# A change to a kernel

A Trainium2 kernel in raw Bass. Each change is traced through the code before it is run; then its result is given, and at the end why.

## The inputs

From the reference program:

~~~python
kernel_name = 'mk_macaron_d1_jaxref_r4_0318c1'
_drawn_inputs = setup_inputs
def setup_inputs(seed: int=0):
    np.random.seed(seed)
    _w = jnp.asarray
    def _L0_attn_setup():
        import jax, jax.numpy as jnp
        import numpy as np
        NUM_HEADS = 16
        ROPE_BASE = 10000.0
        QK_GAIN_INIT = 12.0
        EPS = 1e-06
        ROPE_MASK = jnp.asarray(np.tile([1.0, 0.0], NUM_HEADS // 2), dtype=jnp.float32)
        def _rope_cos_sin(seqlen, head_dim, dtype):
            half = head_dim // 2
            inv_freq = ROPE_BASE ** (-jnp.arange(0, half, dtype=jnp.float32) / half)
            theta = jnp.arange(seqlen, dtype=jnp.float32)[:, None] * inv_freq[None, :]
            return (jnp.cos(theta).astype(dtype), jnp.sin(theta).astype(dtype))
        def _apply_rope(t, cos, sin):
            d2 = t.shape[-1] // 2
            t1, t2 = (t[..., :d2], t[..., d2:])
            c = cos[None, :, None, :]
            s = sin[None, :, None, :]
            return jnp.concatenate([t1 * c - t2 * s, t1 * s + t2 * c], axis=-1)
        def _unit_norm(t):
            return t * jax.lax.rsqrt(jnp.sum(t * t, axis=-1, keepdims=True) + EPS)
        key = jax.random.key(seed)
        k0, k1, k2 = jax.random.split(key, 3)
        B, S, Dm = (2, 512, 512)
        x = jax.random.normal(k0, (B, S, Dm), dtype=jnp.float32)
        w_qkv = jax.random.normal(k1, (Dm, 3 * Dm), dtype=jnp.float32) * Dm ** (-0.5)
        w_out = jax.random.normal(k2, (Dm, Dm), dtype=jnp.float32) * Dm ** (-0.5)
        q_gain = jnp.full((NUM_HEADS,), QK_GAIN_INIT, dtype=jnp.float32)
        return {'x': x, 'w_qkv': w_qkv, 'w_out': w_out, 'q_gain': q_gain}
    _L0_attn_in = _L0_attn_setup()
    def _L0_ffn_setup():
        import jax, jax.numpy as jnp
        import numpy as np
        DIM_IN = 512
        DIM_HIDDEN = 2048
        key = jax.random.key(seed)
        k_x, k_g, k_u, k_d = jax.random.split(key, 4)
        s_in = 1.0 / np.sqrt(DIM_IN)
        s_hid = 1.0 / np.sqrt(DIM_HIDDEN)
        x = jax.random.normal(k_x, (4, 512, DIM_IN), dtype=jnp.float32)
        w_gate = jax.random.uniform(k_g, (DIM_HIDDEN, DIM_IN), jnp.float32, -s_in, s_in)
        w_up = jax.random.uniform(k_u, (DIM_HIDDEN, DIM_IN), jnp.float32, -s_in, s_in)
        w_down = jax.random.uniform(k_d, (DIM_IN, DIM_HIDDEN), jnp.float32, -s_hid, s_hid)
        return {'x': x, 'w_gate': w_gate, 'w_up': w_up, 'w_down': w_down}
    _L0_ffn_in = _L0_ffn_setup()
    _d = {'L0_attn_x': _L0_attn_in['x'], 'L0_attn_w_qkv': _L0_attn_in['w_qkv'], 'L0_attn_w_out': _L0_attn_in['w_out'], 'L0_attn_q_gain': _L0_attn_in['q_gain'], 'L0_ffn_w_gate': _L0_ffn_in['w_gate'], 'L0_ffn_w_up': _L0_ffn_in['w_up'], 'L0_ffn_w_down': _L0_ffn_in['w_down']}
    _x0 = _d['L0_attn_x']
    _d['L0_attn_x'] = jax.random.normal(jax.random.fold_in(jax.random.key(seed), 1), (8, 512, 512), dtype=_x0.dtype)
    del _x0
    return _d
def setup_inputs(seed=0):
    import zlib
    import numpy as np
    out = dict(_drawn_inputs(seed))
    spreads = {'L0_attn_q_gain': (12.0, 0.2)}
    factors = {}
    for name, (base, spread) in spreads.items():
        noise = np.random.default_rng([zlib.crc32(name.encode()), seed]).standard_normal(out[name].shape)
        drawn = base * np.exp(spread * noise) if base else spread * noise
        out[name] = jnp.asarray(drawn.astype(out[name].dtype))
    for name, factor in factors.items():
        out[name] = (out[name] * factor).astype(out[name].dtype)
    return out
~~~

## The kernel

This version passes the check below. Parts that the changes do not touch are left out, as marked.

~~~python
import concourse.bass as bass
from concourse import mybir
from concourse.alu_op_type import AluOpType as ALU
ACT = mybir.ActivationFunctionType
AX_X = mybir.AxisListType.X
RMAX = bass.bass_isa.ReduceOp.max
F32, F16, BF16, I32 = mybir.dt.float32, mybir.dt.float16, mybir.dt.bfloat16, mybir.dt.int32
P = 128
B, S, D, H = 8, 512, 512, 16
HD = D // H
HID = 2048
KC = D // P
TT = S // P
HC = HID // P
HH = H // 2
TH = S // 2
QKV_UNITS = ((1, 2, 2, 3, 2), (1, 2, 2, 3, 3))
GH = 4
# ... lines 19 to 28 left out
def build(nc, x, w_qkv, w_out, q_gain, w_gate, w_up, w_down, rope, out):
    def sb(name, cols, dt):
        return nc.alloc_sbuf_tensor(name, [P, cols], dt)
    WG = sb("WG", 2 * KC * HID, F16)[:, :].rearrange("p (s k n) -> p s k n", s=2, k=KC)
    WU = sb("WU", 2 * KC * HID, F16)[:, :].rearrange("p (s k n) -> p s k n", s=2, k=KC)
    WD = sb("WD", 2 * HC * D, F16)[:, :].rearrange("p (s k n) -> p s k n", s=2, k=HC)
    WQ = sb("WQ", 2 * KC * 3 * D, F16)[:, :].rearrange("p (s k n) -> p s k n", s=2, k=KC)
    WO = sb("WO", 2 * KC * D, F16)[:, :].rearrange("p (s k n) -> p s k n", s=2, k=KC)
    at, place = 0, {}
    for name, words in (("xa", TT * D), ("xt", KC * S), ("ffn", 2 * TH + 2 * TH), ("xn", D), ("qt", HH * S // 2),
                        ("kt", HH * S // 2), ("xb", TT * D), ("v", TT * HH * VW // 2), ("work", 3332),
                        ("yt", S * 2), ("xt2", KC * S)):
# ... lines 41 to 43 left out
    def words(name, first=0, n=None):
        a, size = place[name]
        n = size - first if n is None else n
        assert first + n <= size
        return arena[:, a + first:a + first + n]
    def halves(name, first=0, n=None):
# ... lines 50 to 55 stand in the diff
    QT = halves("qt").rearrange("p (h n) -> p h n", h=HH)
    KT = halves("kt").rearrange("p (h n) -> p h n", h=HH)
    V = halves("v").rearrange("p (t h c) -> p t h c", t=TT, h=HH)
    P32 = words("work", 0, SW)
# ... lines 60 to 67 left out
    fH = [words("ffn", TH * i, TH) for i in range(2)]
    HP = [[halves("ffn", 2 * TH + TH * q + TH // 2 * i, TH // 2) for q in range(2)] for i in range(2)]
    RAW = [arena[:, 2048 * (i + 1):2048 * (i + 2)].rearrange("p (i d) -> p i d", i=4) for i in range(4)]
    WD32 = arena[:, 2048:2048 + HC * D]
    assert place["v"][0] >= 2048 + HC * D and at - KC * 3 * D >= place["work"][0]
    RAWQ = arena[:, at - KC * 3 * D:at].rearrange("p (k n) -> p k n", k=KC)
    WDflat, WQflat = WD.rearrange("p s k n -> p (s k n)").bitcast(F32), WQ.rearrange("p s k n -> p (s k n)").bitcast(F32)
    RAWD = [WDflat[:, HID * i:HID * (i + 1)] for i in range(4)]
    RAWO = WQflat[:, 0:KC * D]
# ... lines 77 to 97 left out
    unscale = sb("unscale", 4, F32)
# ... lines 99 to 109 left out
    carrier = sb("carrier", 3 * TT, F32)
    lnbias = sb("lnbias", 1, F32)
    psum = nc.alloc_psum_tensor("psum", [P, 8 * 512], F32)
    def ps(b, a=0, n=512):
        return psum[:, b * 512 + a:b * 512 + a + n]
    def ps16(b):
        return psum[:, b * 512:(b + 1) * 512].bitcast(F16)
    def turn_bank(u, t):
        return 2 if t % 2 and u != 2 else 3
# ... lines 119 to 122 left out
    names = """c_in raw0 raw1 raw2 raw3 down_in qkv_in out_in c_made wscaled wsent w_tr w_hi w_lo
        dn_tr dn_st gmax_in gmax_all scales wd_hi wd_lo sel_done pro_hi pro_lo dve_pro pool_pro
        x_in0 x_in1 stored0 stored1 x1_done x2_done out_ready var_ready rstd_ready xn_done xt_ps xt_hi xt_lo
# ... lines 126 to 129 left out
    s = {n: nc.alloc_semaphore(n) for n in names.split()}
    def per(eng, it, ahead):
        def wait(name, n, k, batch=0):
            eng.wait_ge(s[name], it * n + (ahead + batch) * n + k)
# ... lines 134 to 152 stand in the diff
        gate, up = ([[(name,) + steps[j]] for name in ("gate", "up")] if j < n else ([], []))
        units = [gate, up, down] if down and down[0][2] == HC else [down, gate, up]
        if 1 <= j <= n:
            units[0] = units[0] + [("gated",) + steps[j - 1]]
            units[1] = units[1] + [("parts",) + steps[j - 1]]
        if down and down[0][2] % HC == HC - 1:
            units[2] = units[2] + [("residual", down[0][1], down[0][2] // HC)]
        if j >= n:
            units = [sum(units, [])]
        return [u for u in units if u]
    def order(fill):
# ... lines 164 to 182 stand in the diff
            point()
        late = {0: [("stats", 0, 2)], 1: [("norm", 0, 2), ("turn", 0, 2), ("stats", 0, 3)],
# ... lines 185 to 195 stand in the diff
        pieces = sum(units, [])
        def some(n=1):
            for _ in range(n):
# ... lines 199 to 201 left out
        o += [("stats", 1, 2), ("stats", 1, 3)]
        some(1)
        for hf in range(2):
            turns = []
            for t in range(TT + 1):
                if t < TT:
                    o.append(("qkv", hf, t))
                o += turns
                turns = []
                if t:
                    o.append(("unit", hf, t - 1))
                if hf == 0 and t == 0:
                    o += [("norm", 1, 2), ("turn", 1, 2), ("norm", 1, 3), ("split", 1, 2)]
                if t < TT:
                    o.append(("qkv out", hf, t))
                else:
                    some(2)
                if t == 0:
                    o += [("y turn", 0, 1)] if hf else []
                    some()
                    o += [] if hf else [("turn", 1, 3), ("split", 1, 3)]
                if t:
                    o.append(("stack", hf, t - 1))
# ... lines 225 to 233 stand in the diff
                if h == GH - 1:
                    o.append(("maxima", hf, 0))
                some()
            o.append(("max rows", hf, 0))
            some()
            for h in range(HH):
                o.append(("scores", hf, h))
                if h:
                    o += [("values", hf, h - 1), ("y out", hf, h - 1)]
                o.append(("exp", hf, h))
                some()
                if h == GH + 1:
                    o.append(("y turn", hf, 0))
                if h < GH:
                    some()
                    o += [("scores max", hf, GH + h), ("row max", hf, GH + h)]
                    if h == GH - 1:
                        o.append(("maxima", hf, 1))
# ... lines 252 to 263 left out
        o += [("out part", 0, 1), ("y turn", 1, 1), ("out part", 0, 2), ("out", 0, 0), ("out residual", 0, 0), ("stats", 2, 0),
              ("out", 0, 1), ("out residual", 0, 1), ("norm", 2, 0), ("out", 0, 2), ("stats", 2, 1),
              ("out part", 0, 3), ("turn", 2, 0), ("norm", 2, 1), ("out residual", 0, 2), ("split", 2, 0),
              ("out", 0, 3), ("turn", 2, 1), ("out residual", 0, 3), ("split", 2, 1), ("stats", 2, 2), ("stats", 2, 3)]
        return o
    def run(stages, fill):
        for name, a, b in order(fill):
            if name in stages:
                stages[name](a, b)
    with nc.Block() as block:
        @block.sync
        def _(sp):
            def half_of(batch, th):
                return batch[th * TH:(th + 1) * TH, :].rearrange("(t p) d -> p t d", p=P)
            sp.dma_start(ropev, rope.rearrange("(t p) c -> p t c", p=P)).then_inc(s["c_in"], 16)
            sp.dma_start(gain[:, 0:H], q_gain.rearrange("(a n) -> a n", a=1).broadcast_to([P, H])).then_inc(s["c_in"], 16)
            for j in range(8):
                w = (w_gate if j < 4 else w_up)[(j % 4) * 512:(j % 4 + 1) * 512, :]
                if j >= 4:
                    sp.wait_ge(s["w_tr"], j - 3)
                sp.dma_start(RAW[j % 4], w.rearrange("(i p) d -> p i d", p=P)).then_inc(s[f"raw{j % 4}"], 16)
                if j >= 4:
                    t = j - 4
                    sp.dma_start(RAWD[t], w_down[t * P:(t + 1) * P, :]).then_inc(s["down_in"], 16)
            sp.dma_start(RAWQ, w_qkv.rearrange("(k p) n -> p k n", p=P)).then_inc(s["qkv_in"], 16)
# ... lines 289 to 304 stand in the diff
        def _(pool):
            n = [0]
            def link(ins):
# ... lines 308 to 315 left out
            for m in (ident, ident16, identb):
                link(nc.gpsimd.affine_select(out=m[:, :], in_=m[:, :], compare_op=ALU.not_equal, fill=1.0,
                                             base=0, pattern=[[-1, P]], channel_multiplier=1))
            link(nc.gpsimd.affine_select(out=maskq[:, :], in_=maskq[:, :], compare_op=ALU.is_ge, fill=MASKED,
                                         base=0, pattern=[[-1, P]], channel_multiplier=1))
            nc.gpsimd.affine_select(out=maskk[:, :], in_=maskk[:, :], compare_op=ALU.is_ge, fill=MASKED,
                                    base=0, pattern=[[1, P]], channel_multiplier=-1).then_inc(s["c_made"], 1)
            pool.wait_ge(s["gmax_in"], 1)
            nc.gpsimd.partition_all_reduce(gall[:, 0:1], gmax[:, 0:1], P, RMAX).then_inc(s["gmax_all"], 1)
            def batch(it, ahead, fill):
# ... lines 326 to 332 stand in the diff
                    wait("ssq_ready", 8, i + 1)
                    nc.gpsimd.tensor_tensor(rn[:, c], ss2[:, c], mhalf[:, :], ALU.pow).then_inc(s["r_ready"], 1)
                def rotate(hf, t):
                    i = hf * TT + t
                    wait("qn_done", 8, i + 1)
                    ev = qn[t % 2].rearrange("p (e o c) -> p e o c", o=2, c=HD)[:, :, 0, :]
                    U = ropeU.rearrange("p (e c) -> p e c", c=HD)
                    W = ropeV.rearrange("p (e c) -> p e c", c=HD)
                    hw = HD // 2
                    def table(a, w):
                        return ropev[:, t, a:a + w].unsqueeze(1).broadcast_to([P, HH, w])
                    nc.gpsimd.tensor_tensor(U, ev, table(0, HD), ALU.mult)
                    nc.gpsimd.tensor_tensor(W[:, :, 0:hw], ev[:, :, hw:HD], table(HD, hw), ALU.mult)
                    turns[0] += 1
                    nc.gpsimd.tensor_tensor(W[:, :, hw:HD], ev[:, :, 0:hw], table(HD + hw, hw), ALU.mult).then_inc(s["pool_chain"], 1)
                    wait("pool_chain", 8, turns[0])
                    nc.gpsimd.tensor_tensor(ev, U, W, ALU.add).then_inc(s["rope_done"], 1)
                def scales(*_):
                    pool.wait_ge(s["gmax_in"], 3)
                    nc.gpsimd.partition_all_reduce(gall[:, 1:3], gmax[:, 1:3], P, RMAX).then_inc(s["gmax_all"], 1)
                def pickers(*_):
                    pool.wait_ge(s["wd_lo"], 4)
                    pool.wait_ge(s["gmax_all"], 2)
                    kr = KT[ST:ST + MR, :, :]
                    krv = kr.rearrange("p (a g) n -> p a g n", g=GH)
                    link(nc.gpsimd.memset(kr, 4096.0))
                    link(nc.gpsimd.affine_select(out=krv, in_=krv, compare_op=ALU.is_ge, fill=0.0, base=0,
                                                 pattern=[[0, 2], [-2, GH], [0, S]], channel_multiplier=1))
                    nc.gpsimd.affine_select(out=krv, in_=krv, compare_op=ALU.is_ge, fill=0.0, base=1,
# ... lines 362 to 370 stand in the diff
                act.wait_ge(s["wsent"], j + 1)
                for i in range(4):
                    c, r = 4 * j + i, RAW[j % 4][:, i, :]
                    ins = nc.scalar.activation(r, r, ACT.Copy, scale=wscale[:, c:c + 1])
                ins.then_inc(s["wscaled"], 1)
            scale_rows(0)
            for j in range(8):
# ... lines 378 to 381 left out
                for k in range(KC):
                    nc.scalar.activation(W[:, 0, k, (j % 4) * 512:(j % 4 + 1) * 512], ps((j % 2) * 4 + k), ACT.Copy).then_inc(s["w_hi"], 1)
            act.wait_ge(s["scales"], 1)
            for q in range(4):
                nc.scalar.activation(WD[:, 0, 4 * q:4 * q + 4, :], WD32[:, 2048 * q:2048 * (q + 1)].rearrange("p (k n) -> p k n", n=D),
                                     ACT.Copy, scale=gscale[:, 0:1]).then_inc(s["wd_hi"], 1)
            def batch(it, ahead, fill):
# ... lines 389 to 399 stand in the diff
                    if t >= 2:
                        wait("st_lo", 8, i - 1)
                    nc.scalar.activation(qn[b2], ps(0), ACT.Square, scale=unscale[:, 1:2]).then_inc(s["sq_done"], 1)
                    nc.scalar.activation(qs[b2], ps(0), ACT.Copy, scale=unscale[:, 1:2]).then_inc(s["qs_done"], 1)
                    wait("v_ps", 8, i + 1)
                    nc.scalar.activation(V[:, t, :, HD:2 * HD], ps(1, 0, 256).rearrange("p (h c) -> p h c", c=HD),
                                         ACT.Copy, scale=2.0 ** -17).then_inc(s["vhi_done"], 1)
                def stack(hf, t):
# ... lines 408 to 412 left out
                    nc.scalar.activation(STK[:, :, 0:HD], q3, ACT.Copy)
                    nc.scalar.activation(STK[:, 0:HH, HD:2 * HD], q3[:, 0:HH, :], ACT.Copy)
                    nc.scalar.activation(STK[:, HH:2 * HH, 2 * HD:ST], q3[:, HH:2 * HH, :], ACT.Copy).then_inc(s["st_hi"], 1)
                def stack_out(hf, t):
                    wait("qt_ps", 8, hf * TT + t + 1)
                    nc.scalar.activation(QT[0:ST, :, t * P:(t + 1) * P], ps16(2)[0:ST, :].rearrange("p (h n) -> p h n", h=HH),
                                         ACT.Copy).then_inc(s["qt_ev"], 1)
                def max_rows(hf, g):
                    wait("mt_ps", 4, hf * 2 + g + 1)
                    nc.scalar.activation(QT[ST:ST + MR, g * GH, :], ps16(3)[ST:ST + MR, 0:S], ACT.Copy).then_inc(s["mt_copied"], 1)
                def exp(hf, h):
# ... lines 424 to 431 left out
                    for c in PCOLS:
                        nc.scalar.activation(PHI[:, c], ps(0, 0, SW)[:, c], ACT.Exp, bias=lnbias[:, 0:1],
                                             scale=hscale[:, k:k + 1]).then_inc(s["phi_done"], 1)
                def y_turn(hf, g):
                    k = hf * 2 + g
                    wait("yt_ps", 4, k + 1)
                    nc.scalar.activation(YT[hf][:, 0, g, :], ps(3), ACT.Copy).then_inc(s["yt_hi"], 1)
                def gated(f, i):
                    step("gu_ps", f, i)
                    step("h_lo", f, i, 2)
                    nc.scalar.activation(fH[i % 2], ps(4 + i % 2, 0, TH), ACT.Tanh, scale=tscale[:, i % HC:i % HC + 1]).then_inc(s["tanh_done"], 1)
                def parts(f, i):
                    step("gated", f, i)
                    step("down_done", f, i, 2)
                    nc.scalar.activation(HP[i % 2][0], fH[i % 2], ACT.Copy).then_inc(s["h_hi"], 1)
                def weights(out_, k):
                    if out_:
                        act.wait_ge(s["scales"], 2)
                        nc.scalar.activation(WO[:, 0], RAWO.rearrange("p (k n) -> p k n", k=KC), ACT.Copy, scale=gscale[:, 2:3]).then_inc(s["pro_hi"], 1)
                    else:
                        act.wait_ge(s["pro_lo"], 1)
                        nc.scalar.activation(WQ[:, 0, k], RAWQ[:, k], ACT.Copy, scale=gscale[:, 1:2]).then_inc(s["pro_hi"], 1)
# ... lines 454 to 463 stand in the diff
            n = [0]
            def link(ins):
                n[0] += 1
# ... lines 467 to 473 left out
            g0, g1, g2, g3, g4 = (gain[:, i * H:(i + 1) * H] for i in range(5))
            link(V_.tensor_scalar(g1.bitcast(I32), g0.bitcast(I32), 0x7FFFFFFF, None, ALU.bitwise_and))
            power_of_two(g2, g1)
            link(V_.reciprocal(g3, g2))
            link(V_.tensor_tensor(g4, g0, g3, ALU.mult))
            link(V_.tensor_scalar(hscale[:, :], g2, 2.0 ** -24, None, ALU.mult))
            def w_scales(j):
# ... lines 481 to 485 left out
                V_.tensor_scalar(wscale[:, c], wrec[:, c], 2.0 ** 13, None, ALU.mult).then_inc(s["wsent"], 1)
            w_scales(0)
            w_scales(1)
            for j in range(8):
# ... lines 490 to 492 left out
                for k in range(KC):
                    dve.wait_ge(s["w_hi"], 4 * j + k + 1)
                    c = slice((j % 4) * 512, (j % 4 + 1) * 512)
                    V_.tensor_tensor(W[:, 1, k, c], ps((j % 2) * 4 + k), W[:, 0, k, c], ALU.subtract).then_inc(s["w_lo"], 1)
# ... lines 497 to 499 left out
            for m in range(16):
                q, t = m // 4, m % 4
                dve.wait_ge(s["dn_tr"], m + 1)
                ins = V_.tensor_tensor(WD32v[:, 4 * q:4 * q + 4, t * P:(t + 1) * P], ps(m % 8).rearrange("p (k n) -> p k n", n=P),
                                       pgu[:, 4 * q:4 * q + 4].unsqueeze(2).broadcast_to([P, 4, P]), ALU.mult)
# ... lines 505 to 510 left out
            link(V_.tensor_scalar(unscale[:, 0:1], gpow[:, 0:1], 2.0 ** -14, None, ALU.mult))
            V_.tensor_scalar(gscale[:, 0:1], grec[:, 0:1], 2.0 ** 13, None, ALU.mult).then_inc(s["scales"], 1)
            dve.wait_ge(s["scales"], 1)
            for q in range(4):
                dve.wait_ge(s["wd_hi"], q + 1)
                V_.scalar_tensor_tensor(out=WD[:, 1, 4 * q:4 * q + 4, :].rearrange("p k n -> p (k n)"), in0=WD32[:, 2048 * q:2048 * (q + 1)], scalar=gscale[:, 0:1],
                                        in1=WD[:, 0, 4 * q:4 * q + 4, :].rearrange("p k n -> p (k n)"), op0=ALU.mult, op1=ALU.subtract).then_inc(s["wd_lo"], 1)
            pro_link = link
            LINKS = 3 * TT * 2 + 2 * TT * 2 + 4 + H * 2
# ... lines 520 to 558 stand in the diff
                    V_.scalar_tensor_tensor(out=fH[i % 2], in0=fH[i % 2], scalar=1.0, in1=g, op0=ALU.add, op1=ALU.mult).then_inc(s["a_done"], 1)
                    step("a_done", f, i)
                    V_.scalar_tensor_tensor(out=fH[i % 2], in0=fH[i % 2], scalar=2.0 ** -50, in1=u, op0=ALU.mult, op1=ALU.mult).then_inc(s["gated"], 1)
                def parts(f, i):
                    step("h_hi", f, i)
# ... lines 564 to 572 stand in the diff
                    wait("sq_done", 8, i + 1)
                    link(V_.tensor_reduce(ss[:, c], qn[t % 2].rearrange("p (h c) -> p h c", c=HD), AX_X, ALU.add))
                    V_.tensor_scalar(ss2[:, c], ss[:, c], QK_EPS, 2.0 ** -24, ALU.add, ALU.mult).then_inc(s["ssq_ready"], 1)
                    wait("vhi_done", 8, i + 1)
                    V_.scalar_tensor_tensor(out=V[:, t, :, 0:HD], in0=ps(1, 0, 256).rearrange("p (h c) -> p h c", c=HD), scalar=2.0 ** -17,
                                            in1=V[:, t, :, HD:2 * HD], op0=ALU.mult, op1=ALU.subtract).then_inc(s["vlo_done"], 1)
                def unit(hf, t):
# ... lines 580 to 582 left out
                    link(V_.tensor_tensor(rn[:, 16 * b2:16 * b2 + HH], rn[:, 16 * b2:16 * b2 + HH], gain[:, 4 * H + hf * HH:4 * H + (hf + 1) * HH], ALU.mult))
                    V_.tensor_tensor(qn[b2].rearrange("p (h c) -> p h c", c=HD), qs[b2].rearrange("p (h c) -> p h c", c=HD),
                                     rn[:, 16 * b2:16 * b2 + 16].unsqueeze(2).broadcast_to([P, 2 * HH, HD]), ALU.mult).then_inc(s["qn_done"], 1)
                def stack(hf, t):
                    wait("st_hi", 8, hf * TT + t + 1)
                    q3 = qn[t % 2].rearrange("p (h c) -> p h c", c=HD)
                    V_.tensor_tensor(STK[:, 0:HH, 2 * HD:ST], q3[:, 0:HH, :], STK[:, 0:HH, 0:HD], ALU.subtract)
                    V_.tensor_tensor(STK[:, HH:2 * HH, HD:2 * HD], q3[:, HH:2 * HH, :], STK[:, HH:2 * HH, 0:HD], ALU.subtract).then_inc(s["st_lo"], 1)
# ... lines 591 to 601 left out
                def maxima(hf, g):
# ... lines 603 to 606 left out
                    src = mnegv[:, :, g * GH:(g + 1) * GH]
                    link(V_.tensor_scalar(mstv[:, :, :, 0], src, 2.0 ** -12, None, ALU.mult))
                    V_.scalar_tensor_tensor(out=mstv[:, :, :, 1], in0=src, scalar=2.0 ** -12, in1=mstv[:, :, :, 0], op0=ALU.mult, op1=ALU.subtract).then_inc(s["mst_done"], 1)
# ... lines 610 to 613 left out
                def exp(hf, h):
                    for m, c in enumerate(PCOLS):
                        wait("phi_done", 32, 2 * (hf * HH + h) + m + 1)
                        V_.tensor_tensor(PLO[:, c], P32[:, c], PHI[:, c], ALU.subtract).then_inc(s["plo_done"], 1)
                def y_out(hf, h):
# ... lines 619 to 622 left out
                    yp = ps(3, 0, TT * YW).rearrange("p (t c) -> p t c", t=TT)
# ... lines 624 to 627 left out
                    V_.tensor_tensor(yv, yp[:, :, HD:2 * HD], yv, ALU.add).then_inc(s["y_read"], 1)
                    wait("y_read", 16, hf * HH + h + 1)
                    V_.tensor_tensor(yv, yv, rec.unsqueeze(2).broadcast_to([P, TT, HD]), ALU.mult).then_inc(s["ynorm_done"], 1)
                def y_turn(hf, g):
                    wait("yt_hi", 4, hf * 2 + g + 1)
# ... lines 633 to 641 stand in the diff
                        pro_link(V_.tensor_reduce(gmax[:, 2:3], RAWO, AX_X, ALU.max, apply_absolute_value=True))
                    else:
                        pro_link(V_.tensor_reduce(qmax[:, k:k + 1], RAWQ[:, k], AX_X, ALU.max, apply_absolute_value=True))
                def scales(*_):
# ... lines 646 to 649 left out
                    pro_link(V_.tensor_scalar(unscale[:, 1:2], gpow[:, 1:2], 2.0 ** -22, None, ALU.mult))
                    pro_link(V_.scalar_tensor_tensor(out=unscale[:, 2:3], in0=gpow[:, 1:2], scalar=2.0 ** -18, in1=gpow[:, 2:3], op0=ALU.mult, op1=ALU.mult))
                    V_.tensor_scalar(gscale[:, 1:3], grec[:, 1:3], 2.0 ** 13, None, ALU.mult).then_inc(s["scales"], 1)
                    dve.wait_ge(s["scales"], 2)
                def weights(out_, k):
                    dve.wait_ge(s["pro_hi"], 1 if out_ else k + 2)
                    W, raw, c = ((WO, RAWO, 2) if out_ else (WQ[:, :, k:k + 1], RAWQ[:, k], 1))
                    V_.scalar_tensor_tensor(out=W[:, 1].rearrange("p k n -> p (k n)"), in0=raw, scalar=gscale[:, c:c + 1],
                                            in1=W[:, 0].rearrange("p k n -> p (k n)"), op0=ALU.mult, op1=ALU.subtract).then_inc(s["pro_lo"], 1)
                run({"magnitude": magnitude, "scales": scales, "weights": weights,
# ... lines 660 to 670 stand in the diff
            def three(o, lhs, rhs, first, last):
                T_.matmul(o, lhs(0), rhs(0), start=first, stop=False)
                T_.matmul(o, lhs(0), rhs(1), start=False, stop=False)
                return T_.matmul(o, lhs(1), rhs(0), start=False, stop=last)
            pe.wait_ge(s["c_made"], 1)
            for j in range(8):
# ... lines 677 to 679 left out
                for k in range(KC):
                    for i in range(4):
                        ins = T_.transpose(ps((j % 2) * 4 + k, i * P, P), RAW[j % 4][:, i, k * P:(k + 1) * P], ident[:, :])
# ... lines 683 to 685 left out
            for m in range(16):
# ... lines 687 to 689 left out
                for i in range(4):
                    ins = T_.transpose(ps(m % 8, i * P, P), RAWD[t][:, (4 * q + i) * P:(4 * q + i + 1) * P], ident[:, :])
                ins.then_inc(s["dn_tr"], 1)
            pe.wait_ge(s["wd_lo"], 4)
# ... lines 694 to 710 stand in the diff
                def half_product(f, i, W, at):
# ... lines 712 to 723 stand in the diff
                def down(f, i):
# ... lines 725 to 748 stand in the diff
                        ins = three(ps(0).rearrange("p (a n) -> p a n", a=2), lambda q: XT[0][:, q, kc, t * P:(t + 1) * P],
                                    lambda q: WQ[:, q, kc, 0:2 * D].rearrange("p (a n) -> p a n", a=2)[:, :, hf * 256:(hf + 1) * 256], kc == 0, kc == KC - 1)
                    ins.then_inc(s["qk_ps"], 1)
                    for kc in range(KC):
                        ins = three(ps(1, 0, 256), lambda q: XT[0][:, q, kc, t * P:(t + 1) * P],
                                    lambda q: WQ[:, q, kc, 2 * D + hf * 256:2 * D + (hf + 1) * 256], kc == 0, kc == KC - 1)
                    ins.then_inc(s["v_ps"], 1)
                def stack_turn(hf, t):
                    i = hf * TT + t
                    wait("st_lo", 8, i + 1)
                    if i == 0:
                        wait(*bank2[0])
                    elif t:
# ... lines 762 to 765 left out
                    take(bank3, "kt_ev", 8, i + 1)
# ... lines 767 to 821 left out
                def y_turn(hf, g):
                    k = hf * 2 + g
                    wait("ynorm_done", 16, GH * (k + 1))
                    take(bank3, "yt_lo", 4, k + 1)
                    for t in range(TT):
                        ins = T_.transpose(ps(3, t * P, P), Yf[g][:, t].rearrange("p h c -> p (h c)"), ident[:, :])
                    ins.then_inc(s["yt_ps"], 1)
                def out_chunks(t, chunks):
                    for kc in chunks:
                        ins = three(ps(t % 3), lambda q: YT[kc // 2][:, q, kc % 2, t * P:(t + 1) * P], lambda q: WO[:, q, kc, :], kc == 0, kc == KC - 1)
                    return ins
                def out_part(_, t):
                    if t == 3:
                        wait("x2_done", TT, 1)
                    elif t == 0:
                        wait("yt_lo", 4, 3)
                        wait("phi_done", 32, 32)
                    out_chunks(t, range(KC - 1))
                def out_product(_, t):
                    wait("yt_lo", 4, 4)
                    out_chunks(t, [KC - 1]).then_inc(s["op_ps"], 1)
# ... lines 843 to 852 stand in the diff
    half = HD // 2
    freq = np.float32(10000.0) ** (-np.arange(half, dtype=np.float32) / np.float32(half))
    theta = np.arange(S, dtype=np.float32)[:, None] * freq[None, :]
    c, sn = np.cos(theta), np.sin(theta)
    return np.concatenate([c, c, -sn, sn], axis=1).astype(np.float32)
def kernel(**inputs):
# ... lines 859 to 863 left out
    for name in _INS:
        a = np.ascontiguousarray(inputs[name])
        arrays[f"in_{name}"] = a
        args.append(nc.dram_tensor(f"in_{name}", a.shape, F32, kind="ExternalInput").ap())
    arrays["rope_table"] = rope_table()
    args.append(nc.dram_tensor("rope_table", (S, 64), F32, kind="ExternalInput").ap())
    args.append(nc.dram_tensor("out", (B, S, D), F32, kind="ExternalOutput").ap())
# ... lines 871 to 873 left out
~~~

## The check

Each version is built for the chip and then run in the instruction-level simulator with its race detector on. The run must end, and the outputs must be finite and agree with the reference within bounds. A version can fail by a data race, a semaphore race, a deadlock, NaN or inf, wrong values, a read of memory that it has not written, or a refusal by the build. The simulator fills memory that was never written with NaN and refuses most reads of bytes that still belong to an earlier tile. The race detector takes semaphore waits and drains, with what follows from them, as order. Queue order serves between TensorE's matmuls and transposes, except in the row-tile case below; on another engine it does not order a compute instruction's write after an earlier compute instruction's read, whatever the distance. It also counts as data races, when nothing orders them, two engines on one PSUM bank and 32-partition quadrant, reads included; two matmuls from different row tiles of one tiling mode into one bank and quadrant; and two Pool instructions in which different Q7 cores both read or both write the same 16 partitions, the cores being counted from each operand's start partition. A wait on an engine's compute instruction covers its earlier compute instructions. Most reads of SBUF or PSUM bytes last written under another tensor's name are refused, padding included.

## Change 1, to the kernel above

~~~diff
--- before.py
+++ after.py
@@ -50,6 +50,8 @@
         return words(name, first, n).bitcast(F16)
     xa = words("xa").rearrange("p (t d) -> p t d", t=TT)
     xb = words("xb").rearrange("p (t d) -> p t d", t=TT)
+    def x1_of(fill):
+        return xa if fill == "first" else xb
     xn = [words("xn"), words("qt", 0, D)]
     XT = [halves(n).rearrange("p (s k n) -> p s k n", s=2, k=KC) for n in ("xt", "xt2")]
     YT = [halves(n, 0, 2 * S).rearrange("p (s k n) -> p s k n", s=2, k=2) for n in ("yt", "xt")]
@@ -134,19 +136,30 @@
         return wait
     def per_step(wait, fill):
         place_of = {fi: j for j, fi in enumerate(stream(fill))}
+        late = 0 if fill in ("first", "second") else STEPS
         def step(name, f, i, back=0):
             j = place_of[f, i] - back
-            if fill is not False:
-                wait(name, 2 * STEPS, j + 1 - STEPS)
-            elif j >= 0:
-                wait(name, 2 * STEPS, j + 1)
+            if fill != "first" or j >= 0:
+                wait(name, 2 * STEPS, j + 1 - late)
         return step
+    AHEAD_X = 4
+    def norm_of(fill, u, t):
+        if fill == "first":
+            return {0: t, 1: 4 + t if t < 2 else 8 + t, AHEAD_X: 6 + t, 2: 12 + t}[u]
+        if fill == "second":
+            return {3: t, 1: 4 + t, 2: 8 + t}[u]
+        return {3: t - 4, 0: t, 1: 4 + t, 2: 8 + t}[u]
+    def ffn_norm(f):
+        return {0: 0, 1: 3, 2: AHEAD_X}[f]
     STEPS = 2 * HC
     AHEAD = 2
     def stream(fill):
-        first = [(0, i) for i in range(STEPS)] if fill is not None else []
-        second = [(1, i) for i in range(STEPS)] if fill is not False else []
-        return second[:AHEAD] + first + second[AHEAD:]
+        first, second, ahead = ([(f, i) for i in range(STEPS)] for f in range(3))
+        if fill == "first":
+            return first + ahead
+        if fill == "loop":
+            return second[:AHEAD] + first + second[AHEAD:]
+        return second
     def ffn_units(steps, j):
         n = len(steps)
         down = [("down",) + steps[j - 2]] if j >= 2 else []
@@ -164,19 +177,20 @@
         o = []
         steps = stream(fill)
         units = [ffn_units(steps, j) for j in range(len(steps) + 2)]
-        if fill is None:
+        if fill == "last":
             before = {0: [("norm", 3, 2), ("turn", 3, 2), ("norm", 3, 3), ("split", 3, 2)], 1: [("turn", 3, 3), ("split", 3, 3)]}
             for j, point in enumerate(units):
                 o += sum(point, []) + before.get(j, [])
             return o
         def point():
             o.extend(sum(units.pop(0), []))
-        if fill:
+        if fill != "first":
+            v = 0 if fill == "loop" else 1
             (g0, u0), (a0, g1, u1), (d0, g2, u2) = (units.pop(0) for _ in range(3))
-            o += [("norm", 3, 2), ("stats", 0, 0)] + g0 + [("turn", 3, 2), ("norm", 3, 3), ("stats", 0, 1), ("split", 3, 2)]
-            o += u0 + [("turn", 3, 3), ("norm", 0, 0), ("split", 3, 3)] + a0 + g1
-            o += [("turn", 0, 0), ("norm", 0, 1), ("split", 0, 0)] + u1
-            o += [("turn", 0, 1)] + d0 + [("split", 0, 1)] + g2 + u2
+            o += [("norm", 3, 2), ("stats", v, 0)] + g0 + [("turn", 3, 2), ("norm", 3, 3), ("stats", v, 1), ("split", 3, 2)]
+            o += u0 + [("turn", 3, 3), ("norm", v, 0), ("split", 3, 3)] + a0 + g1
+            o += [("turn", v, 0), ("norm", v, 1), ("split", v, 0)] + u1
+            o += [("turn", v, 1)] + d0 + [("split", v, 1)] + g2 + u2
         else:
             o += [("stats", 0, 0), ("stats", 0, 1), ("norm", 0, 0), ("turn", 0, 0), ("norm", 0, 1), ("split", 0, 0),
                   ("turn", 0, 1), ("split", 0, 1)]
@@ -185,11 +199,14 @@
                 2: [("split", 0, 2), ("norm", 0, 3), ("turn", 0, 3)], 3: [("split", 0, 3)],
                 HC + 2: [("stats", 1, 0)], HC + 3: [("norm", 1, 0), ("turn", 1, 0), ("stats", 1, 1)], HC + 4: [("split", 1, 0)],
                 HC + 5: [("norm", 1, 1), ("turn", 1, 1)], HC + 6: [("split", 1, 1)]}
-        if not fill:
+        if fill == "first":
+            for t in range(TT):
+                for j, name in ((0, "stats"), (1, "norm"), (1, "turn"), (2, "split")):
+                    late.setdefault(HC + 8 + 2 * t + j, []).append((name, AHEAD_X, t))
             late.update({4: [("magnitude", 0, 0)], 5: [("magnitude", 0, 1)], 6: [("magnitude", 0, 2)],
                          7: [("magnitude", 0, 3)], 8: [("magnitude", 1, 0)], 10: [("scales", 0, 0)], 11: [("pickers", 0, 0)], 12: [("weights", 1, 0)],
                          14: [("weights", 0, 0)], 15: [("weights", 0, 1)], 16: [("weights", 0, 2)], 17: [("weights", 0, 3)]})
-        for i in range(STEPS + 2):
+        for i in range(STEPS + 2 if fill != "second" else 0):
             if i:
                 point()
             o += late.get(i, [])
@@ -225,9 +242,8 @@
                 some(QKV_UNITS[hf][t])
                 if t:
                     turns = [("stack turn", hf, t - 1), ("stack out", hf, t - 1)]
-                if fill or t == TT:
-                    o += turns
-                    turns = []
+                o += turns
+                turns = []
             some()
             for h in range(GH):
                 o += [("scores max", hf, h), ("row max", hf, h)]
@@ -289,16 +305,22 @@
             sp.dma_start(RAWO.rearrange("p (k n) -> p k n", k=KC), w_out.rearrange("(k p) n -> p k n", p=P)).then_inc(s["out_in"], 16)
             for th in range(2):
                 sp.dma_start(xa[:, 2 * th:2 * th + 2, :], half_of(x[0], th)).then_inc(s[f"x_in{th}"], 16)
-            with sp.Fori(0, B - 1) as it:
+            sp.wait_ge(s["wd_lo"], 4)
+            for th in range(2):
+                sp.dma_start(xb[:, 2 * th:2 * th + 2, :], half_of(x[1], th)).then_inc(s[f"x_in{th}"], 16)
+            for th in range(2):
+                sp.wait_ge(s["out_ready"], 2 * th + 2)
+                sp.dma_start(half_of(out[0], th), xa[:, 2 * th:2 * th + 2, :]).then_inc(s[f"stored{th}"], 16)
+            with sp.Fori(0, B - 2) as it:
                 for th in range(2):
-                    sp.wait_ge(s["x2_done"], it * TT + 2 * th + 2)
-                    sp.dma_start(xa[:, 2 * th:2 * th + 2, :], half_of(x[it + 1], th)).then_inc(s[f"x_in{th}"], 16)
+                    sp.wait_ge(s["x2_done"], it * TT + TT + 2 * th + 2)
+                    sp.dma_start(xb[:, 2 * th:2 * th + 2, :], half_of(x[it + 2], th)).then_inc(s[f"x_in{th}"], 16)
                 for th in range(2):
-                    sp.wait_ge(s["out_ready"], it * TT + 2 * th + 2)
-                    sp.dma_start(half_of(out[it], th), xb[:, 2 * th:2 * th + 2, :]).then_inc(s[f"stored{th}"], 16)
+                    sp.wait_ge(s["out_ready"], it * TT + TT + 2 * th + 2)
+                    sp.dma_start(half_of(out[it + 1], th), xa[:, 2 * th:2 * th + 2, :]).then_inc(s[f"stored{th}"], 16)
             for th in range(2):
                 sp.wait_ge(s["out_ready"], (B - 1) * TT + 2 * th + 2)
-                sp.dma_start(half_of(out[B - 1], th), xb[:, 2 * th:2 * th + 2, :]).then_inc(s[f"stored{th}"], 16)
+                sp.dma_start(half_of(out[B - 1], th), xa[:, 2 * th:2 * th + 2, :]).then_inc(s[f"stored{th}"], 16)
             for th in range(2):
                 sp.wait_ge(s[f"stored{th}"], 16 * B)
         @block.gpsimd
@@ -326,7 +348,7 @@
                 wait = per(pool, it, ahead)
                 turns = [0]
                 def stats(u, t):
-                    wait("var_ready", 12, 4 * u + t + 1)
+                    wait("var_ready", 12, norm_of(fill, u, t) + 1)
                     nc.gpsimd.tensor_tensor(rstd[:, t:t + 1], var2[:, t:t + 1], mhalf[:, 0:1], ALU.pow).then_inc(s["rstd_ready"], 1)
                 def qkv_out(hf, t):
                     i, c = hf * TT + t, slice(16 * (t % 2), 16 * (t % 2) + 16)
@@ -362,9 +384,10 @@
                                             pattern=[[0, 2], [2, GH], [0, S]], channel_multiplier=-1).then_inc(s["sel_done"], 1)
                     pool.wait_ge(s["sel_done"], 1)
                 run({"stats": stats, "qkv out": qkv_out, "unit": rotate, "scales": scales, "pickers": pickers}, fill)
-            batch(0, 0, False)
-            with pool.Fori(0, B - 1) as it:
-                batch(it, 1, True)
+            batch(0, 0, "first")
+            batch(0, 1, "second")
+            with pool.Fori(0, B - 2) as it:
+                batch(it, 2, "loop")
         @block.scalar
         def _(act):
             def scale_rows(j):
@@ -389,11 +412,8 @@
                 wait = per(act, it, ahead)
                 step = per_step(wait, fill)
                 def split(u, t):
-                    if u < 3:
-                        wait("xt_ps", 12, 4 * u + t + 1)
-                    else:
-                        wait("xt_ps", 12, 8 + t + 1, -1)
-                    nc.scalar.activation(XT[u // 2][:, 0, :, t * P:(t + 1) * P], ps(turn_bank(u, t)).rearrange("p (k n) -> p k n", k=KC), ACT.Copy).then_inc(s["xt_hi"], 1)
+                    wait("xt_ps", 12, norm_of(fill, u, t) + 1)
+                    nc.scalar.activation(XT[u > 1][:, 0, :, t * P:(t + 1) * P], ps(turn_bank(u, t)).rearrange("p (k n) -> p k n", k=KC), ACT.Copy).then_inc(s["xt_hi"], 1)
                 def qkv_out(hf, t):
                     i, b2 = hf * TT + t, t % 2
                     wait("qk_ps", 8, i + 1)
@@ -454,10 +474,11 @@
                 run({"split": split, "qkv out": qkv_out, "stack": stack, "stack out": stack_out, "max rows": max_rows,
                      "weights": weights,
                      "exp": exp, "y turn": y_turn, "gated": gated, "parts": parts}, fill)
-            batch(0, 0, False)
-            with act.Fori(0, B - 1) as it:
-                batch(it, 1, True)
-            batch(0, B, None)
+            batch(0, 0, "first")
+            batch(0, 1, "second")
+            with act.Fori(0, B - 2) as it:
+                batch(it, 2, "loop")
+            batch(0, B, "last")
         @block.vector
         def _(dve):
             V_ = nc.vector
@@ -520,39 +541,40 @@
             def batch(it, ahead, fill):
                 wait = per(dve, it, ahead)
                 step = per_step(wait, fill)
-                n = [0]
+                n = [2 * TT if fill == "second" else 0]
                 def link(ins):
                     n[0] += 1
                     ins.then_inc(s["dve_chain"], 1)
                     wait("dve_chain", LINKS, n[0])
+                def normed(u):
+                    return {0: x1_of(fill), 1: x1_of(fill), 2: xa, 3: xa, AHEAD_X: xb}[u]
                 def stats(u, t):
-                    src = (xa, xa, xb)[u]
-                    if u == 0:
+                    src = normed(u)
+                    if u == AHEAD_X:
+                        wait(f"x_in{t // 2}", 16, 32)
+                    elif u == 0:
                         wait(f"x_in{t // 2}", 16, 16)
                     else:
                         wait(f"x{u}_done", TT, t + 1)
                     n[0] += 1
                     V_.bn_stats(stat[:, 6 * t:6 * t + 6], src[:, t, :]).then_inc(s["dve_chain"], 1)
                     wait("dve_chain", LINKS, n[0])
-                    V_.memset(carrier[:, 4 * u + t:4 * u + t + 1], 0.0)
+                    V_.memset(carrier[:, 4 * (u % 3) + t:4 * (u % 3) + t + 1], 0.0)
                     link(V_.bn_aggr(mv[:, 2 * t:2 * t + 2], stat[:, 6 * t:6 * t + 6]))
                     V_.tensor_scalar(var2[:, t:t + 1], mv[:, 2 * t + 1:2 * t + 2], LN_EPS, 2.0 ** -18, ALU.add, ALU.mult).then_inc(s["var_ready"], 1)
                 def norm(u, t):
-                    src = (xa, xa, xb, xb)[u]
-                    k, batch = (4 * u + t, 0) if u < 3 else (8 + t, -1)
-                    wait("rstd_ready", 12, k + 1, batch)
-                    if k >= 2 or fill is not False:
-                        wait("xt_ps", 12, k - 1, batch)
+                    src = normed(u)
+                    k = norm_of(fill, u, t)
+                    wait("rstd_ready", 12, k + 1)
+                    if k >= 2 or fill != "first":
+                        wait("xt_ps", 12, k - 1)
                     if t % 2 and u == 2:
                         wait("s2_ps", 32, 32)
                     V_.tensor_scalar(xn[t % 2], src[:, t, :], mv[:, 2 * t:2 * t + 1], rstd[:, t:t + 1], ALU.subtract, ALU.mult).then_inc(s["xn_done"], 1)
                 def split(u, t):
-                    if u < 3:
-                        wait("xt_hi", 12, 4 * u + t + 1)
-                    else:
-                        wait("xt_hi", 12, 8 + t + 1, -1)
+                    wait("xt_hi", 12, norm_of(fill, u, t) + 1)
                     c = slice(t * P, (t + 1) * P)
-                    V_.tensor_tensor(XT[u // 2][:, 1, :, c], ps(turn_bank(u, t)).rearrange("p (k n) -> p k n", k=KC), XT[u // 2][:, 0, :, c], ALU.subtract).then_inc(s["xt_lo"], 1)
+                    V_.tensor_tensor(XT[u > 1][:, 1, :, c], ps(turn_bank(u, t)).rearrange("p (k n) -> p k n", k=KC), XT[u > 1][:, 0, :, c], ALU.subtract).then_inc(s["xt_lo"], 1)
                 def gated(f, i):
                     g, u = ps(4 + i % 2, 0, TH), ps(4 + i % 2, TH, TH)
                     step("tanh_done", f, i)
@@ -564,9 +586,9 @@
                     V_.tensor_tensor(HP[i % 2][1], fH[i % 2], HP[i % 2][0], ALU.subtract).then_inc(s["h_lo"], 1)
                 def residual(f, th):
                     step("down_done", f, HC * (th + 1) - 1)
-                    dst, name = ((xa, "x1_done"), (xb, "out_ready"))[f]
+                    dst, name = ((x1_of(fill), "x1_done"), (xa, "out_ready"), (xb, "x1_done"))[f]
                     for t in (2 * th, 2 * th + 1):
-                        V_.scalar_tensor_tensor(out=dst[:, t, :], in0=ps(6 * f + t % 2), scalar=unscale[:, 0:1], in1=dst[:, t, :],
+                        V_.scalar_tensor_tensor(out=dst[:, t, :], in0=ps((6 if f else 0) + t % 2), scalar=unscale[:, 0:1], in1=dst[:, t, :],
                                                 op0=ALU.mult, op1=ALU.add).then_inc(s[name], 1)
                 def qkv_out(hf, t):
                     i, c = hf * TT + t, slice(16 * (t % 2), 16 * (t % 2) + 16)
@@ -633,9 +655,9 @@
                     V_.tensor_tensor(YT[hf][:, 1, g, :], ps(3), YT[hf][:, 0, g, :], ALU.subtract).then_inc(s["yt_lo"], 1)
                 def out_residual(_, t):
                     wait("op_ps", TT, t + 1)
-                    if t % 2 == 0 and fill:
+                    if t % 2 == 0 and fill != "first":
                         wait(f"stored{t // 2}", 16, 16, -1)
-                    V_.scalar_tensor_tensor(out=xb[:, t, :], in0=ps(t % 3), scalar=unscale[:, 2:3], in1=xa[:, t, :], op0=ALU.mult, op1=ALU.add).then_inc(s["x2_done"], 1)
+                    V_.scalar_tensor_tensor(out=xa[:, t, :], in0=ps(t % 3), scalar=unscale[:, 2:3], in1=x1_of(fill)[:, t, :], op0=ALU.mult, op1=ALU.add).then_inc(s["x2_done"], 1)
                 def magnitude(out_, k):
                     dve.wait_ge(s["out_in" if out_ else "qkv_in"], 16)
                     if out_:
@@ -660,11 +682,12 @@
                      "stats": stats, "norm": norm, "split": split, "gated": gated, "parts": parts, "residual": residual,
                      "qkv out": qkv_out, "unit": unit, "stack": stack, "stack out": stack_out, "row max": row_max,
                      "maxima": maxima, "max rows": max_rows, "exp": exp, "y out": y_out, "y turn": y_turn, "out residual": out_residual}, fill)
-                assert fill is None or n[0] == LINKS, (n[0], LINKS)
-            batch(0, 0, False)
-            with dve.Fori(0, B - 1) as it:
-                batch(it, 1, True)
-            batch(0, B, None)
+                assert fill == "last" or n[0] == LINKS + 2 * TT * (fill == "first"), (n[0], LINKS)
+            batch(0, 0, "first")
+            batch(0, 1, "second")
+            with dve.Fori(0, B - 2) as it:
+                batch(it, 2, "loop")
+            batch(0, B, "last")
         @block.tensor
         def _(pe):
             T_ = nc.tensor
@@ -694,17 +717,17 @@
             def batch(it, ahead, fill):
                 wait = per(pe, it, ahead)
                 step = per_step(wait, fill)
-                bank3 = [("xt_lo", 12, 10, -1) if fill is not False else None]
-                bank2 = [None]
+                bank3 = [("xt_lo", 12, norm_of(fill, 3, 1) + 1) if fill != "first" else None]
+                bank2 = [("x2_done", TT, 3, -1) if fill == "second" else None]
                 scored = [None]
                 def take(last, *reader):
                     if last[0]:
                         wait(*last[0])
                     last[0] = reader
                 def turn(u, t):
-                    k, batch = (4 * u + t, 0) if u < 3 else (8 + t, -1)
-                    wait("xn_done", 12, k + 1, batch)
-                    take(bank3 if turn_bank(u, t) == 3 else bank2, "xt_lo", 12, k + 1, batch)
+                    k = norm_of(fill, u, t)
+                    wait("xn_done", 12, k + 1)
+                    take(bank3 if turn_bank(u, t) == 3 else bank2, "xt_lo", 12, k + 1)
                     for kc in range(KC):
                         ins = T_.transpose(ps(turn_bank(u, t), kc * P, P), xn[t % 2][:, kc * P:(kc + 1) * P], ident[:, :])
                     ins.then_inc(s["xt_ps"], 1)
@@ -712,12 +735,12 @@
                     th, c = i // HC, i % HC
                     for kc in range(KC):
                         ins = three(ps(4 + i % 2, at, TH), lambda q: W[:, q, kc, c * P:(c + 1) * P],
-                                    lambda q: XT[f][:, q, kc, th * TH:(th + 1) * TH], kc == 0, kc == KC - 1)
+                                    lambda q: XT[f > 0][:, q, kc, th * TH:(th + 1) * TH], kc == 0, kc == KC - 1)
                     return ins
                 def gate(f, i):
                     step("gated", f, i, 2)
                     if i % HC == 0:
-                        wait("xt_lo", 12, 8 * f + 2 * (i // HC + 1), -f)
+                        wait("xt_lo", 12, norm_of(fill, ffn_norm(f), 2 * (i // HC) + 1) + 1)
                     half_product(f, i, WG, 0)
                 def up(f, i):
                     half_product(f, i, WU, TH).then_inc(s["gu_ps"], 1)
@@ -725,24 +748,26 @@
                     th, c = i // HC, i % HC
                     step("h_lo", f, i)
                     if c == 0 and th:
-                        wait(("x1_done", "out_ready")[f], TT, 2, -f)
-                    elif c == 0 and f == 0 and fill:
+                        wait(*(("x1_done", TT, 2), ("out_ready", TT, 2, -1), ("x1_done", TT, TT + 2))[f])
+                    elif c == 0 and f == 0 and fill != "first":
                         wait("x2_done", TT, TT, -1)
                     for t in range(2):
-                        ins = three(ps(6 * f + t), lambda q: HP[i % 2][q][:, t * P:(t + 1) * P], lambda q: WD[:, q, c, :], c == 0, c == HC - 1)
+                        ins = three(ps((6 if f else 0) + t), lambda q: HP[i % 2][q][:, t * P:(t + 1) * P], lambda q: WD[:, q, c, :], c == 0, c == HC - 1)
                     ins.then_inc(s["down_done"], 1)
                 def qkv(hf, t):
                     i = hf * TT + t
                     if hf == 0:
-                        wait("xt_lo", 12, 4 + t + 1)
+                        wait("xt_lo", 12, norm_of(fill, 1, t) + 1)
                     if t:
                         wait("qs_done", 8, i)
                         wait("vlo_done", 8, i)
                     elif hf:
                         wait("phi_done", 32, 2 * HH)
+                    elif fill == "second":
+                        wait("x2_done", TT, TT, -1)
                     else:
                         wait("x1_done", TT, TT)
-                    if fill is False and i == 0:
+                    if fill == "first" and i == 0:
                         wait("pro_lo", 0, 1 + KC)
                         wait("sel_done", 0, 1)
                     for kc in range(KC):
@@ -843,10 +868,11 @@
                 run({"turn": turn, "gate": gate, "up": up, "down": down, "qkv": qkv, "stack turn": stack_turn, "scores max": scores_max,
                      "max rows": max_rows, "scores": scores, "values": values, "y turn": y_turn,
                      "out part": out_part, "out": out_product}, fill)
-            batch(0, 0, False)
-            with pe.Fori(0, B - 1) as it:
-                batch(it, 1, True)
-            batch(0, B, None)
+            batch(0, 0, "first")
+            batch(0, 1, "second")
+            with pe.Fori(0, B - 2) as it:
+                batch(it, 2, "loop")
+            batch(0, B, "last")
 _INS = ["L0_attn_x", "L0_attn_w_qkv", "L0_attn_w_out", "L0_attn_q_gain", "L0_ffn_w_gate", "L0_ffn_w_up", "L0_ffn_w_down"]
 def rope_table():
     import numpy as np
~~~

### Trace

1. Hunks in order.
- `x1_of`: x1 lives in xa for "first", in xb otherwise.
- `per_step`, `norm_of`, `ffn_norm`, `stream`: new counts; "first" runs f=0 and then f=2, the first FFN of batch 1.
- `order`: AHEAD_X stats, norm, turn and split from point 24; "second" uses v=1 and no filler loop; turns are emitted at once.
- SP: x[1] goes to xb after `wd_lo` 4; outputs are stored from xa; the loop runs B-2 trips.
- Pool, ACT, DVE, PE: four batch forms; XT index `u > 1`, `f > 0`; banks 6/7 for f=1 and f=2; carrier `u % 3`; new waits on bank2, qkv and down.

2. Norm counts. "first" has u0 at 0..3, u1 at 4,5, AHEAD at 6..9, u1 at 10,11, and u2 t=0,1 at 12,13, so 14 norms. Issue order: `HC + 3` and `HC + 5` for (1,0),(1,1), points 25..31 for AHEAD, then (1,2),(1,3). "second" has base 12: u3 t=2,3 at 14,15, u1 at 16..19, u2 at 20,21. Loop trip 0 has base 24: u3 gives 24+(2-4)=22, continuous. Trip 5 has base 84 and ends at 94; "last" has base 96, t=2 gives 94. `var_ready` follows the same indices.

3. FFN step counts. "first" makes 64. "second" has base 64 and late 0, ending at 96. Loop trip 0 is 128-32=96, and each trip adds 64; after six trips 480. "last" is 512-32=480. A `back` of 2 in "second" at j=0 waits for 63, the second-last step of "first".

4. Units. "first" has 66; the else branch pops one (the printed `point()` there), the loop pops 33, so j=0..33 are out before `("stats", 1, 2)`. Could that stat wait for a residual behind it on DVE? `residual(0,1)` is in unit 33, already issued. "second" has 34 units, 3 popped, 31 left as pieces.

5. DVE chain. AHEAD adds 2*TT=8 links to "first": LINKS+8. "second" starts `n` at 8 with base LINKS, has two sets of stats instead of three, and ends at LINKS. The assertion agrees.

6. x1 and x2. `x1_done` reaches 4 for batch 0 and 8 for batch 1 inside "first". `stats(1,t)` in "second" waits for 4+t+1, met by `residual(2, ...)`. Loop trip 0 waits from 8+1. `down(2, ...)` second half waits for 6. `out_ready` in "second" uses base 0 and k=2. Each agrees.

7. Banks. f=2 writes 6 and 7 in "first"; `down(1,0)` in "second" reuses 6 after `step("h_lo", f, i)`, a DVE increment issued after `residual(2,1)`, and a wait covers earlier DVE instructions. bank3 starts "second" at 12+1+1=14, the `xt_lo` of (2,1). bank2 starts at `x2_done` 3, the reader of `ps(2)`. qkv in "second" replaces the x1 wait by `x2_done` 4, which covers the readers of banks 0 and 1.

8. XT[1] at AHEAD. It lies in xt2, under RAWQ, last read by DVE `weights` at point 17. The ACT split at point 26 waits `xt_ps`, which follows `xn_done` from a later DVE norm, so those reads are over. `mv` and `rstd` columns 0,1 are rewritten after `split(1,0)` and `split(1,1)`, whose `xt_hi` waits cover the norms; columns 2,3 are reused after AHEAD's splits.

9. xb load. Words: xa 0, xt 2048, ffn 4096, xn 5120, qt 5632, kt 7680, xb 9728. WD32 ends at 10240 and so overlaps 512 words of xb. `sp.wait_ge(s["wd_lo"], 4)` closes it: DVE has read the last quarter, and it waited for `wd_hi` 4 before that. The bytes are safe.

10. Is the semaphore of that load safe? x[0] is sent with `.then_inc(s[f"x_in{th}"], 16)`, and nothing on SP waits for it. Then SP waits only `wd_lo` 4 and sends x[1] with the same `x_in{th}`. DVE's `stats(0,0)` waits `x_in0` >= 16, and in the DVE queue it stands after the fourth `wd_lo` increment. So once `wd_lo` is 4, DVE's wait for 16 and SP's issue of the second `x_in0` transfer run side by side. No printed line makes `wd_lo` depend on x[0]; hidden prologue lines are not guessed at.

11. Could queue order save it? The Trainium skill's DMA page says completion is not FIFO per issuing engine, and that two DMAs in flight on one semaphore can let a wait pass early, since the later one's engines fill the count. With 12 from x[0] and 4 from x[1] the value is 16 while part of xa is missing. The wait can be met by different increments. Before the change, x[it+1] was sent only after `x2_done`, which follows DVE's wait on the earlier load, so both the old code and the new loop are ordered.

12. Later loads. The `x_in` >= 32 wait in AHEAD follows the wait for 16, and the third load waits `x2_done` 4+2, after it on DVE. Loop trip 0 waits for 48. These are ordered, and `x2_done` also protects xb, last read by `out_residual`.

13. Stores. `out_residual` in "second" waits `stored0` 16*(1-1)+16=16 before rewriting xa. The loop waits 32 at trip 0, after the store of out[1]. SP waits `x2_done` 6, then `out_ready` 6 for out[1]; "second" makes the first, and the FFN1 of trip 0 the second. No cycle appears.

14. Weighing. Counts, banks and buffers close. The remaining fault is `x_in0` and `x_in1`, each raised by a second unordered load while DVE's first wait for 16 may be pending. It comes early, at the start of "first". The x[0] load was issued much earlier, so values probably stay right; the race detector should report the unordered increment. Forecast: a semaphore race.

Verdict before the run: it fails with a semaphore race (chance of passing: 24 in 100).

### Result

The version failed with a semaphore race.

~~~text
SemaphoreRace: SP (I-75) increments semaphore 126:x_in0 from 16 to 32 and is not ordered after DVE (I-3086)'s wait for it >= 16, which can be met by SP (I-72) (incremented it to 16) and also by this update: on hardware the wait may pass after either.
~~~

## Trying a fix

Steps 10 and 11 found it: SP (I-75), the x[1] load, raises `x_in0` from 16 to 32 unordered with DVE (I-3086)'s wait for 16. `x_in1` has the same slip. SP must wait for 16 from x[0] on each semaphore before its second load.

~~~diff
--- before.py
+++ after.py
@@ -308,4 +308,5 @@
             sp.wait_ge(s["wd_lo"], 4)
             for th in range(2):
+                sp.wait_ge(s[f"x_in{th}"], 16)
                 sp.dma_start(xb[:, 2 * th:2 * th + 2, :], half_of(x[1], th)).then_inc(s[f"x_in{th}"], 16)
             for th in range(2):
~~~

Each second increment now follows all 16 counts of the x[0] load, which are the counts DVE's wait takes, so that wait can no longer pass on the x[1] load. SP waits only for its own earlier transfers, so no cycle arises and no count changes. Later loads are ordered through `x2_done`. The remaining risk is a second fault in the new bank waits or the xb lifetime, hidden by this stop; the traced counts make that less likely. Chance of passing: 85 in 100.

The patched version passed the check.

The run confirms that waiting for 16 on each `x_in` semaphore before its second load ends the race; the patched version was not run on a chip. The patch cures the fault: the x[0] counts are complete before x[1] can add any. Each half of x[1] gives up its overlap with the same half of x[0]; the early prefetch stays. A separate semaphore pair for x[1] would be another place to mend, with DVE's wait counts changed to match.

## Why change 1 failed

The rule comes from how waits for at least a count work: an increment that the wait did not count is safe when it is ordered after the wait, or after the increments that the wait counted. Before the change, the `x2_done` wait ahead of each reload gave the first of these orders.

A chip is exposed too. x[0] is issued well before the `wd_lo` wait ends, so a stale read would likely be rare; not run.

The trace in hindsight. The forecast was right. Steps 10 and 11 decided it, and they hold. One detail of step 1 is false: it gives Pool four batch forms, but Pool has three, "first", "second" and "loop", and only ACT, DVE and PE also run "last". That does not touch the verdict. The recount gives FFN bases 64, 96 and 480, norm indices 14, 22 and 94, a 512-word overlap of WD32 with xb, and later `x_in` waits of 32 and 48, all as traced. Step 10 noted the hidden prologue lines; the result settles that they hold no ordering that helps. Step 12's clearance of the later loads agrees with the patched version, which adds waits only before the x[1] load.

To carry over. When a prefetch is moved earlier and reuses a load's semaphore, check that the new load's increments are ordered either after all the increments that the consumer's pending wait counts or after that wait itself, whether the issuing queue waits for these directly or for a signal of any engine that follows them. A wait that only frees the destination bytes does not order the semaphore.
